# A change to a kernel

A Trainium2 kernel in Tile for eight cores. Each change is traced through the code before it is run; then its result is given, and at the end why.

## The inputs

From the reference program:

~~~python
kernel_name = 'mk_adaln_d1_jaxref_r2_9c056e'
~~~

The reference program's inputs, by name, type and shape, before any split over the cores:

~~~text
L0_attn_x: bfloat16 [8, 1024, 512]
L0_attn_wq: bfloat16 [4, 512, 128]
L0_attn_wk: bfloat16 [4, 512, 128]
L0_attn_wv: bfloat16 [4, 512, 128]
L0_attn_wo: bfloat16 [512, 512]
L0_ffn_W1: bfloat16 [512, 2048]
L0_ffn_b1: bfloat16 [2048]
L0_ffn_W2: bfloat16 [2048, 512]
L0_ffn_b2: bfloat16 [512]
L0_c: bfloat16 [8, 512]
L0_wmod: bfloat16 [512, 3072]
~~~

## The kernel

This version passes the check below. Parts that the changes do not touch are left out, as marked.

~~~python
import numpy as np
import ml_dtypes
from concourse import bass, mybir
from concourse.libnrt import (
    PhysicalAddress,
    get_dma_mask_from_physical,
    logical_to_physical_core_id,
)
AF = mybir.ActivationFunctionType
ALU = mybir.AluOpType
AX = mybir.AxisListType
BF = mybir.dt.bfloat16
F32 = mybir.dt.float32
I32 = mybir.dt.int32
P = 128
T, D, NH, DH, INTER = 1024, 512, 4, 128, 2048
RC_LO, RC_HI = 1e-25, 1e20
NT = T // P
ALL = ("core_a", "core_b", "hbm")
POOL = mybir.EngineType.Pool
PE = mybir.EngineType.PE
ACT = mybir.EngineType.Activation
DVE = mybir.EngineType.DVE
SP = mybir.EngineType.SP
def input_shard_spec():
    return {"L0_attn_x": (ALL, None, None), "L0_c": (ALL, None)}
def _rope_tables():
    half = 32
    dims = np.arange(half, dtype=np.float32)
    freqs = np.power(np.float32(10000.0), -dims / np.float32(half)).astype(np.float32)
    rad = np.arange(T, dtype=np.float32)[None, :] * freqs[:, None]
    tab = np.stack([np.cos(rad), np.sin(rad)], axis=1)
    tab = np.tile(tab, (4, 1, 1))
    return np.ascontiguousarray(tab.astype(ml_dtypes.bfloat16))
def kernel(tc, ins, outs):
    nc = tc.nc
    x_in, c_in = ins["L0_attn_x"], ins["L0_c"]
    out = outs[0]
    tab_dram = nc.inline_tensor(_rope_tables(), name="rope_tab")
    per = tc.sbuf_pool(name="per", bufs=1)
    psum = tc.psum_pool(name="psum", bufs=1)
    with per as per, psum as psum:
        def pt(shape, dt, tag, bufs, name=None):
            return psum.tile(shape, dt, tag=tag, bufs=bufs, name=name or tag)
        def mm_tile():
            return pt([P, 512], F32, "mm", 5)
        x_sb = per.tile([P, NT, D], BF, name="x_sb")
        wo_sb = per.tile([P, NH, D], BF, name="wo_sb")
        w1_sb = per.tile([P, 4, INTER], BF, name="w1_sb")
        w2_sb = per.tile([P, 16, D], BF, name="w2_sb")
        b1_raw = per.tile([P, 16], BF, name="b1_raw")
        b1_sb = per.tile([P, 16], F32, name="b1_sb")
        b2_sb = per.tile([P, D], BF, name="b2_sb")
        ident = per.tile([P, P], BF, name="ident")
        ones = per.tile([P, P], BF, name="ones")
        modc = per.tile([P, 24], F32, name="modc")
        gaB = per.tile([P, D], BF, name="gaB")
        gbB = per.tile([P, D], BF, name="gbB")
        b2g = per.tile([P, D], F32, name="b2g")
        x1 = per.tile([P, NT, D], F32, name="x1")
        oT = per.tile([P, NH, T], BF, name="oT")
        out_sb = per.tile([P, NT, D], BF, name="out_sb")
        early = tc.sbuf_pool(name="early", bufs=1)
        with early as early:
            w_raw = early.tile([P, 2, NH, 4, DH], BF, tag="PT", bufs=2, name="w_raw")
            wk_raw, wq_raw = w_raw[:, 0], w_raw[:, 1]
            wv_raw = early.tile([P, NH, 4, DH], BF, name="wv_raw")
            wmod = [per.tile([P, 4, D], BF, tag="hT", bufs=2, name="wmod0"), early.tile([P, 4, D], BF, tag="PT", bufs=2, name="wmod1")]
            c_sb = early.tile([P, 4], BF, name="c_sb")
            tab = early.tile([P, 2, T], BF, name="tab")
            xv = x_in[0].rearrange("(t p) d -> p t d", p=P)
            wmv = ins["L0_wmod"].rearrange("(p k) n -> p k n", k=4)
            def load_w(raw, nm, eng):
                eng.dma_start(out=raw, in_=ins[nm].rearrange("h (p k) e -> p h k e", k=4))
            nc.sync.dma_start(out=x_sb[:, 0:1, :], in_=xv[:, 0:1, :])
            nc.sync.dma_start(out=c_sb[:], in_=c_in[0].rearrange("(p k) -> p k", k=4))
            nc.sync.dma_start(out=x_sb[:, 1:2, :], in_=xv[:, 1:2, :])
            nc.sync.dma_start(out=x_sb[:, 2:4, :], in_=xv[:, 2:4, :])
            nc.sync.dma_start(out=wmod[0][:], in_=wmv[:, :, 0:D])
            nc.sync.dma_start(out=wmod[1][:], in_=wmv[:, :, D : 2 * D])
            load_w(wv_raw[:], "L0_attn_wv", nc.sync)
            load_w(wk_raw, "L0_attn_wk", nc.sync)
            nc.sync.dma_start(out=tab[:, :, 0:512], in_=tab_dram[:, :, 0:512])
            nc.sync.dma_start(out=x_sb[:, 4:8, :], in_=xv[:, 4:8, :])
            load_w(wq_raw, "L0_attn_wq", nc.sync)
            nc.sync.dma_start(out=tab[:, :, 512:1024], in_=tab_dram[:, :, 512:1024])
            wmod2 = per.tile([P, 4, 4 * D], BF, tag="hT", bufs=2, name="wmod2")
            nc.sync.dma_start(out=wmod2[:], in_=wmv[:, :, 2 * D : 6 * D])
            nc.sync.dma_start(out=wo_sb[:], in_=ins["L0_attn_wo"].rearrange("(h p) n -> p h n", p=P))
            nc.sync.dma_start(out=b1_raw[:], in_=ins["L0_ffn_b1"].rearrange("(p m) -> p m", m=16))
            nc.sync.dma_start(out=b2_sb[:], in_=ins["L0_ffn_b2"][:].unsqueeze(0).broadcast_to([P, D]))
            nc.sync.dma_start(out=w1_sb[:], in_=ins["L0_ffn_W1"].rearrange("(k p) n -> p k n", p=P))
            nc.sync.dma_start(out=w2_sb[:], in_=ins["L0_ffn_W2"].rearrange("(p m) n -> p m n", m=16))
            nc.gpsimd.memset(ones[:], 1.0)
            nc.gpsimd.affine_select(
                out=ident[:], in_=ones[:], pattern=[[1, P]], compare_op=ALU.is_equal,
                fill=0.0, base=0, channel_multiplier=-1,
            )
            warm = per.tile([P, 512], BF, name="warm")
            nc.gpsimd.memset(warm[:], 1.0)
            eps = early.tile([P, 1], F32, name="eps")
            nc.vector.memset(eps[:], 1e-5)
            junk = early.tile([P, 2], F32, name="junk")
            def warm_up(n):
                mp = mm_tile()
                for _ in range(n):
                    nc.tensor.matmul(mp[:], lhsT=warm[:, 0:P], rhs=warm[:], start=True, stop=True)
            sc = early.tile([P, 4], F32, name="sc")
            sc2 = early.tile([P, 4, 2], BF, name="sc2")
            def silu_c():
                nc.gpsimd.tensor_scalar(out=sc[:], in0=sc[:], scalar1=1.0, scalar2=None, op0=ALU.add)
                nc.vector.reciprocal(out=sc[:], in_=sc[:])
                nc.gpsimd.tensor_tensor(out=sc[:], in0=c_sb[:], in1=sc[:], op=ALU.mult)
                nc.gpsimd.tensor_copy(out=sc2[:, :, 0], in_=sc[:])
                nc.gpsimd.tensor_tensor(out=sc2[:, :, 1], in0=sc[:], in1=sc2[:, :, 0], op=ALU.subtract)
            def mod_cols(mp, src, col0, strided, b0, nblk):
                for b in range(b0, b0 + nblk):
                    for k in range(4):
                        if strided:
                            lhsT = src[:, k, b % 4 : b % 4 + 4 * (P - 1) + 1 : 4]
                        else:
                            lhsT = src[:, k, col0 + b * P : col0 + (b + 1) * P]
                        nc.tensor.matmul(
                            mp[:, 2 * b : 2 * b + 2], lhsT=lhsT, rhs=sc2[:, k, :],
                            start=k == 0, stop=k == 3,
                        )
            def mod_reduce(mp, dst0, nblk):
                nc.vector.tensor_reduce(
                    out=modc[:, dst0 : dst0 + nblk],
                    in_=mp[:, 0 : 2 * nblk].rearrange("p (b two) -> p b two", two=2),
                    axis=AX.X, op=ALU.add,
                )
            def newton(var, v, y, a):
                nc.vector.tensor_scalar(out=v, in0=var, scalar1=1e-5, scalar2=None, op0=ALU.add)
                nc.vector.tensor_scalar(
                    out=y.bitcast(I32), in0=v.bitcast(I32), scalar1=1, scalar2=None, op0=ALU.logical_shift_right)
                nc.vector.tensor_scalar(
                    out=y.bitcast(I32), in0=y.bitcast(I32), scalar1=-1.0, scalar2=float(0x5F3759DF),
                    op0=ALU.mult, op1=ALU.add,
                )
                for _ in range(2):
                    nc.vector.scalar_tensor_tensor(out=a, in0=y, scalar=-0.5, in1=v, op0=ALU.mult, op1=ALU.mult)
                    nc.vector.tensor_tensor(out=a, in0=a, in1=y, op=ALU.mult)
                    nc.vector.scalar_tensor_tensor(out=y, in0=a, scalar=1.5, in1=y, op0=ALU.add, op1=ALU.mult)
            def ln_stats(pool, src_fn, n, tag):
                mv = pool.tile([P, n, 2], F32, tag=tag + "mv", bufs=2, name=tag + "mv")
                for i in range(n):
                    st = pool.tile([P, 6], F32, tag=tag + "st", bufs=4, name=tag + "st")
                    nc.vector.bn_stats(out=st[:], in_=src_fn(i))
                    nc.vector.bn_aggr(out=mv[:, i, :], in_=st[:])
                v = pool.tile([P, n], F32, tag=tag + "v", bufs=2, name=tag + "v")
                y = pool.tile([P, n], F32, tag=tag + "y", bufs=2, name=tag + "y")
                a = pool.tile([P, n], F32, tag=tag + "a", bufs=2, name=tag + "a")
                newton(mv[:, :, 1], v[:], y[:], a[:])
                return mv, y
            def ln_apply(dst, src, mv, y, i):
                nc.vector.tensor_scalar(
                    out=dst, in0=src, scalar1=mv[:, i, 0:1], scalar2=y[:, i : i + 1],
                    op0=ALU.subtract, op1=ALU.mult,
                )
            xnT = per.tile([P, 4, T], BF, tag="xh", bufs=1, name="xnT")
            QT = early.tile([P, NH, T], BF, name="QT")
            KT = early.tile([P, NH, T], BF, name="KT")
            V = early.tile([P, NT, NH, DH + 2], BF, name="V")
            nc.gpsimd.memset(V[:, :, :, DH : DH + 1], 1.0)
            xns1 = {}
            mv1 = early.tile([P, NT, 2], F32, name="mv1")
            sd1 = early.tile([P, NT], F32, name="sd1")
            rs1 = early.tile([P, NT], F32, name="rs1")
            nb1 = early.tile([P, NT], F32, name="nb1")
            for g in range(2):
                xns1[g] = [per.tile([P, D], BF, tag="xn2", bufs=4, name="xn") for _ in range(4)]
            st1 = {}
            def ln1_bn(t):
                st1[t] = early.tile([P, 6], F32, tag="l1st", bufs=4, name="l1st")
                nc.vector.bn_stats(out=st1[t][:], in_=x_sb[:, t, :])
            def ln1_ag(t):
                nc.vector.bn_aggr(out=mv1[:, t, :], in_=st1[t][:])
            def ln1_sd(t0, t1):
                nc.scalar.activation(sd1[:, t0:t1], mv1[:, t0:t1, 1], AF.Sqrt, bias=eps[:, 0:1])
            def ln1_rs(t0, t1):
                nc.vector.reciprocal(out=rs1[:, t0:t1], in_=sd1[:, t0:t1])
            def ln1_apply(t, by_act):
                dst = xns1[t // 4][t % 4][:]
                if by_act:
                    nc.scalar.activation(
                        dst, x_sb[:, t, :], AF.Identity, bias=nb1[:, t : t + 1], scale=rs1[:, t : t + 1])
                else:
                    nc.vector.tensor_scalar(
                        out=dst, in0=x_sb[:, t, :], scalar1=mv1[:, t, 0:1], scalar2=rs1[:, t : t + 1],
                        op0=ALU.subtract, op1=ALU.mult,
                    )
            def ln1_tps():
                return [pt([P, 2, 512], BF, "tr", 1), pt([P, 2, 512], BF, "mm", 5)]
            def ln1_transpose(g, tps, order=(0, 1, 2, 3)):
                for i in order:
                    for k in range(4):
                        nc.tensor.transpose(
                            tps[k // 2][:, k % 2, i * P : (i + 1) * P], xns1[g][i][:, k : k + 4 * (P - 1) + 1 : 4],
                            ident[:],
                        )
            def ln1_evac(g, tps, parts=1):
                w = 512 // parts
                for part in range(parts):
                    for kk in range(2):
                        for k2 in range(2):
                            k = kk * 2 + k2
                            c0 = part * w
                            dst = xnT[:, k, g * 512 + c0 : g * 512 + c0 + w]
                            src = tps[kk][:, k2, c0 : c0 + w]
                            if kk == 0:
                                nc.vector.tensor_scalar(
                                    out=dst, in0=src, scalar1=modc[:, 4 + k : 5 + k], scalar2=modc[:, k : k + 1],
                                    op0=ALU.mult, op1=ALU.add,
                                )
                            else:
                                nc.scalar.activation(
                                    dst, src, AF.Identity, bias=modc[:, k : k + 1], scale=modc[:, 4 + k : 5 + k])
            wk_s = early.tile([P, 4, 4, P], BF, name="wk_s")
            wq_s = early.tile([P, 4, 4, P], BF, name="wq_s")
            def reorder(dst, raw, eng):
                for s in range(2):
                    eng.tensor_copy(
                        out=dst[:, :, s, :].rearrange("p k (h e) -> p k h e", h=NH),
                        in_=raw[:, :, :, s * 32 : s * 32 + 32].rearrange("p h k e -> p k h e"),
                    )
                for s in range(2):
                    eng.tensor_copy(
                        out=dst[:, :, 2 + s, :].rearrange("p k (h e) -> p k h e", h=2),
                        in_=raw[:, 2 * s : 2 * s + 2, :, 64:128].rearrange("p h k e -> p k h e"),
                    )
            def rope(dst, eo, g):
                gs = slice(g * 512, (g + 1) * 512)
                e, o = eo
                cs, sn = tab[:, 0, gs], tab[:, 1, gs]
                pr = [early.tile([P, 512], BF, tag="pr%d" % j, bufs=2, name="pr") for j in range(4)]
                nc.vector.tensor_tensor(out=pr[0][:], in0=e[:], in1=cs, op=ALU.mult)
                nc.vector.tensor_tensor(out=pr[1][:], in0=o[:], in1=sn, op=ALU.mult)
                eng = nc.gpsimd if g == 0 else nc.vector
                eng.tensor_tensor(out=pr[2][:], in0=e[:], in1=sn, op=ALU.mult)
                nc.gpsimd.tensor_tensor(out=pr[3][:], in0=o[:], in1=cs, op=ALU.mult)
                for r, (a, b, op) in enumerate(((0, 1, ALU.subtract), (2, 3, ALU.add))):
                    for h in range(NH):
                        hs = slice(32 * h, 32 * h + 32)
                        nc.vector.tensor_tensor(
                            out=dst[32 * r : 32 * r + 32, h, gs], in0=pr[a][hs, :], in1=pr[b][hs, :], op=op)
            def qk_units(dst, w, g):
                gs = slice(g * 512, (g + 1) * 512)
                eo = []
                for s in range(4):
                    mp = mm_tile()
                    for k in range(4):
                        nc.tensor.matmul(mp[:], lhsT=w[:, k, s, :], rhs=xnT[:, k, gs], start=k == 0, stop=k == 3)
                    if s < 2:
                        t = early.tile([P, 512], BF, tag="eo%d" % s, bufs=2, name="eo")
                        nc.scalar.copy(t[:], mp[:])
                        eo.append(t)
                    else:
                        for h2 in range(2):
                            nc.scalar.copy(dst[64:128, 2 * (s - 2) + h2, gs], mp[64 * h2 : 64 * h2 + 64, :])
                    yield
                    if s == 1:
                        rope(dst, eo, g)
            def v_units(g):
                for t in range(4 * g, 4 * g + 4):
                    mp = mm_tile()
                    for k in range(4):
                        nc.tensor.matmul(
                            mp[:].rearrange("p (h e) -> p h e", h=NH), lhsT=xnT[:, k, t * P : (t + 1) * P],
                            rhs=wv_raw[:, :, k, :], start=k == 0, stop=k == 3,
                        )
                    nc.scalar.copy(V[:, t, :, 0:DH], mp[:].rearrange("p (h e) -> p h e", h=NH))
                    yield
            o_tiles = {}
            PTs = {}
            rcs = early.tile([P, 2 * NT * NH // 2], F32, name="rcs")
            okt = early.tile([P, NT * NH], F32, name="okt")
            okm = early.tile([P, 1], F32, name="okm")
            okb = early.tile([P, 1], BF, name="okb")
            flag = early.tile([1, 1], I32, name="flag")
            def safe_flag():
                nc.vector.tensor_scalar(out=okt[:], in0=rcs[:], scalar1=RC_LO, scalar2=None, op0=ALU.is_ge)
                nc.vector.scalar_tensor_tensor(
                    out=okt[:], in0=rcs[:], scalar=RC_HI, in1=okt[:], op0=ALU.is_le, op1=ALU.mult)
                nc.vector.tensor_reduce(out=okm[:], in_=okt[:], axis=AX.X, op=ALU.min)
                nc.vector.tensor_copy(out=okb[:], in_=okm[:])
            def safe_count():
                op = pt([P, 2, DH + 2], F32, "o", 2)
                nc.tensor.matmul(op[0:1, 0, 0:1], lhsT=okb[:], rhs=ones[:, 0:1], start=True, stop=True)
                nc.vector.tensor_scalar(
                    out=flag[:], in0=op[0:1, 0, 0:1], scalar1=P - 0.5, scalar2=None, op0=ALU.is_lt)
            def redo_with_true_max(mp_f21):
                fa = early.tile([P, 2, T], F32, tag="PT", bufs=2, name="fa")
                fb = early.tile([P, 2, T], BF, tag="PT", bufs=2, name="fb")
                sb, rel, pb, pbT = fa[:, 0, :], fa[:, 1, :], fb[:, 0, :], fb[:, 1, :]
                sm = early.tile([P, 12], F32, name="sm")
                row0, mx, rc, y, v, a = (sm[:, i : i + 1] for i in range(6))
                st, mv = sm[:, 6:12], early.tile([P, 2], F32, name="smv")
                o = o_tiles[0][:, 0, :]
                oTt = oT[:, :, 0:P]
                nc.gpsimd.iota(rel, pattern=[[1, T]], base=0, channel_multiplier=-1, allow_small_or_imprecise_dtypes=True)
                nc.vector.memset(row0, 0.0)
                with tc.For_i(0, NT, 1) as t:
                    ts = bass.ds(t * P, P)
                    t1 = bass.ds(t, 1)
                    with tc.For_i(0, NH, 1) as h:
                        h1 = bass.ds(h, 1)
                        nc.vector.tensor_scalar(
                            out=sb, in0=rel, scalar1=row0, scalar2=-1e30 * DH, op0=ALU.is_gt, op1=ALU.mult)
                        for c in range(2):
                            cs = slice(c * 512, (c + 1) * 512)
                            mp = pt([P, 512], F32, "o", 2)
                            nc.tensor.matmul(
                                mp[:].unsqueeze(1), lhsT=QT[:, h1, ts].rearrange("p a q -> p (a q)"), rhs=KT[:, h1, cs],
                                start=True, stop=True)
                            nc.vector.tensor_tensor(out=sb[:, cs], in0=sb[:, cs], in1=mp[:], op=ALU.add)
                        nc.vector.reduce_max(out=mx, in_=sb, axis=AX.X)
                        nc.vector.tensor_scalar(out=mx, in0=mx, scalar1=-1.0 / DH, scalar2=None, op0=ALU.mult)
                        nc.scalar.activation(pb, sb, AF.Exp, scale=1.0 / DH, bias=mx)
                        tp = pt([P, NT, P], BF, "tr", 1)
                        for j in range(NT):
                            nc.tensor.transpose(tp[:, j, :], pb[:, j * P : (j + 1) * P], ident[:])
                        nc.vector.tensor_copy(out=pbT, in_=tp[:].rearrange("p j q -> p (j q)"))
                        op = pt([P, 2, DH + 2], F32, "o", 2)
                        for j in range(NT):
                            nc.tensor.matmul(
                                op[:, 0:1, 0 : DH + 1], lhsT=pbT[:, j * P : (j + 1) * P], rhs=V[:, j, h1, 0 : DH + 1],
                                start=j == 0, stop=j == NT - 1,
                            )
# ... lines 330 to 372 left out
            def attn_s(g, h, after=None):
                PT = early.tile([P, NT, 512], BF, tag="PT", bufs=2, name="PT")
# ... lines 375 to 393 left out
            def attn_pv(g, h):
                PT = PTs[g, h]
# ... lines 396 to 441 left out
            def ln2_norm(g):
                mv, y = ln_stats(per, lambda i: x1[:, g * 4 + i, :], 4, "l2")
                xns2[g] = []
                for i in range(4):
                    xn = per.tile([P, D], BF, tag="xn2", bufs=4, name="xn2")
                    ln_apply(xn[:], x1[:, g * 4 + i, :], mv, y, i)
                    xns2[g].append(xn)
# ... lines 449 to 464 left out
            def ffn1_units(g):
                if g not in hTs:
                    hTs[g] = per.tile([P, 16, 512], BF, tag="hT", bufs=2, name="hT")
# ... lines 468 to 482 left out
            f2_psum = {}
            def ffn2_units(t, c0, c1):
                hT = hTs[t // 4]
                i = t % 4
                mp = mm_tile()
                f2_psum[t] = mp
                for m in range(16):
                    nc.tensor.matmul(
                        mp[:, 0 : c1 - c0], lhsT=hT[:, m, i * P : (i + 1) * P], rhs=w2_sb[:, m, c0:c1],
                        start=m == 0, stop=m == 15,
                    )
                    if m % 4 == 3 and m < 15:
                        yield
                nc.vector.tensor_tensor(
                    out=out_sb[:, t, c0:c1], in0=mp[:, 0 : c1 - c0], in1=x1[:, t, c0:c1], op=ALU.add)
                yield
            def gate_prep(col0, nm):
                g = early.tile([P, 4], F32, tag="gt", bufs=2, name="gt")
                m = early.tile([P, 4], F32, tag="gm", bufs=2, name="gm")
                src = modc[:, col0 : col0 + 4]
                nc.vector.scalar_tensor_tensor(out=m[:], in0=src, scalar=-1.0, in1=src, op0=ALU.mult, op1=ALU.max)
                nc.vector.tensor_scalar(out=m[:], in0=m[:], scalar1=0.25, scalar2=None, op0=ALU.max)
                nc.vector.tensor_scalar(out=g[:], in0=src, scalar1=0.0, scalar2=2.0, op0=ALU.is_ge, op1=ALU.mult)
                nc.vector.scalar_tensor_tensor(out=g[:], in0=g[:], scalar=-1.0, in1=m[:], op0=ALU.add, op1=ALU.mult)
                dg = early.tile([P, 4, P], BF, tag="dg", bufs=2, name="dg")
                for kk in range(4):
                    nc.vector.tensor_scalar(
                        out=dg[:, kk, :], in0=ident[:], scalar1=g[:, kk : kk + 1], scalar2=None, op0=ALU.mult)
                return dg
            def gate_unit(dg, dst):
                mp = mm_tile()
                nc.tensor.matmul(
                    mp[:], lhsT=ones[:], rhs=dg[:].rearrange("p k e -> p (k e)"), start=True, stop=True)
                nc.scalar.copy(dst[:], mp[:])
                yield
            def run(*gens):
                for g in gens:
                    for _ in g:
                        pass
            def chain(*gens):
                for g in gens:
                    yield from g
            def take(gen, n):
                for _ in range(n):
                    next(gen)
                    yield
            def merge(main, fill, ratio, acc=0.0):
                for _ in main:
                    acc += ratio
                    while acc >= 1.0:
                        next(fill, None)
                        acc -= 1.0
            def attn_units(g, after=None, before_last=None):
                prev = None
                for h in range(NH):
                    pv = attn_pv(g, prev) if prev is not None else iter(())
                    for _ in attn_s(g, h, after):
                        next(pv, None)
                        yield
                    for _ in pv:
                        yield
                    prev = h
                if before_last is not None:
                    before_last()
                yield from attn_pv(g, prev)
            def w2_scale(m, eng):
                eng.tensor_tensor(out=w2_sb[:, m, :], in0=w2_sb[:, m, :], in1=gbB[:], op=ALU.mult)
            def add_b2g(t):
                nc.gpsimd.tensor_tensor(out=x1[:, t, :], in0=x1[:, t, :], in1=b2g[:], op=ALU.add)
            h2T = per.tile([P, 4, T], BF, tag="xh", bufs=1, name="h2T")
            o_tiles[0] = early.tile([P, 4, D], BF, name="o0")
            o_tiles[1] = early.tile([P, 4, D], BF, name="o1")
            with tc.manual_schedule(engines={PE, ACT, DVE, POOL}):
                nc.scalar.activation(junk[:, 0:1], eps[:], AF.Exp)
                nc.scalar.activation(sc[:], c_sb[:], AF.Exp, scale=-1.0)
                nc.scalar.activation(junk[:, 1:2], eps[:], AF.Sqrt)
                warm_up(13)
                ln1_bn(0)
                silu_c()
                ln1_bn(1)
                ln1_ag(0)
                ln1_ag(1)
                ln1_bn(2)
                ln1_sd(0, 2)
                ln1_bn(3)
                ln1_rs(0, 2)
                ln1_ag(2)
                nc.vector.scalar_tensor_tensor(
                    out=nb1[:, 0:2], in0=mv1[:, 0:2, 0], scalar=-1.0, in1=rs1[:, 0:2], op0=ALU.mult, op1=ALU.mult)
                ln1_ag(3)
                ln1_sd(2, 4)
                ln1_apply(0, True)
                ln1_apply(1, False)
                ln1_rs(2, 4)
                ln1_apply(2, False)
                ln1_apply(3, False)
                mp = mm_tile()
                tps = ln1_tps()
                mod_cols(mp, wmod[0], 0, True, 0, 4)
                ln1_transpose(0, tps, (1, 0))
                mod_cols(mp, wmod[1], 0, True, 4, 4)
                ln1_transpose(0, tps, (2, 3))
                warm_up(2)
                nc.scalar.activation(junk[:, 0:1], junk[:, 0:1], AF.Exp)
                mod_reduce(mp, 0, 8)
                nc.vector.tensor_scalar(out=modc[:, 4:8], in0=modc[:, 4:8], scalar1=1.0, scalar2=None, op0=ALU.add)
                ln1_evac(0, tps, 2)
                reorder(wk_s, wk_raw, nc.vector)
                run(v_units(0))
                for t in range(4, 8):
                    ln1_bn(t)
                for t in range(4, 8):
                    ln1_ag(t)
            with tc.manual_schedule(engines={PE, POOL}):
                reorder(wq_s, wq_raw, nc.gpsimd)
                newton(mv1[:, 4:8, 1], sd1[:, 4:8], rs1[:, 4:8], nb1[:, 4:8])
                for t in range(4, 8):
                    ln1_apply(t, False)
                run(qk_units(KT, wk_s, 0))
                q0 = qk_units(QT, wq_s, 0)
                next(q0)
                next(q0)
                tps = ln1_tps()
                ln1_transpose(1, tps)
                ln1_evac(1, tps)
                run(q0)
                mp = mm_tile()
                mod_cols(mp, wmod2, 0, False, 0, 16)
                k1 = qk_units(KT, wk_s, 1)
                next(k1)
                next(k1)
                dgs = {}
                def prep():
                    mod_reduce(mp, 8, 16)
                    nc.vector.tensor_scalar(
                        out=modc[:, 16:20], in0=modc[:, 16:20], scalar1=1.0, scalar2=None, op0=ALU.add)
                    dgs["a"] = gate_prep(8, "ga")
                    dgs["b"] = gate_prep(20, "gb")
                    return
                    yield
                def gate_units():
                    yield from gate_unit(dgs["a"], gaB)
                    for h in range(NH):
                        nc.vector.tensor_tensor(out=wo_sb[:, h, :], in0=wo_sb[:, h, :], in1=gaB[:], op=ALU.mult)
                    yield from gate_unit(dgs["b"], gbB)
                    nc.gpsimd.tensor_copy(out=b1_sb[:], in_=b1_raw[:])
                    nc.gpsimd.tensor_tensor(out=b2g[:], in0=b2_sb[:], in1=gbB[:], op=ALU.mult)
                v1 = v_units(1)
                kq1 = chain(k1, prep(), qk_units(QT, wq_s, 1), take(v1, 1), gate_units(), v1)
                merge(attn_units(0, None, lambda: next(kq1)), kq1, 7 / 20, 0.7)
                def after(h):
                    for m in range(2 * h, 2 * h + 2):
                        w2_scale(m, nc.gpsimd)
                a1 = attn_units(1, after)
                for n in (1, 1, 1):
                    for _ in range(n):
                        next(kq1, None)
                    next(a1)
                    if n == 1:
                        next(a1)
                ao = attn_out_units(0)
                next(ao)
                next(kq1, None)
                next(a1)
                run(kq1)
                merge(ao, a1, 1.0)
                ln2_norm(0)
                for _ in range(16):
                    next(a1, None)
                merge(ln2_units(0), a1, 4.0)
                f0 = ffn1_units(0)
# ... lines 654 to 667 left out
                unsafe = nc.values_load(
                    flag[0:1, 0:1], min_val=0, max_val=1,
                    skip_runtime_bounds_check_because="the flag is the result of a comparison, 0 or 1",
                )
                run(f0)
                f20 = ffn2_units(0, 0, D)
                f21 = ffn2_units(1, 0, D)
# ... lines 675 to 680 left out
                next(f21)
                run(l2)
                next(f21)
                for t in range(4, NT):
                    add_b2g(t)
            with tc.If(unsafe != 0, preferred_fallthrough_block=False):
                redo_with_true_max(f2_psum[1])
        late = tc.sbuf_pool(name="late", bufs=1)
        with late as late:
            gath = late.tile([P, NT, 7, D], BF, name="gath")
            chunks = [(t, 0, 512) for t in range(5)] + [(t, c, c + 256) for t in range(5, 8) for c in (0, 256)]
            with tc.collective(
                replica_groups=[list(range(8))], shared_outs=[gath[:]], sems=len(chunks)
            ) as cc:
                ov = out.rearrange("b (t p) d -> p t b d", p=P)
# ... lines 696 to 701 left out
                def send(ci):
                    t, c0, c1 = chunks[ci]
                    for arm in tc.SwitchCoreId([POOL, SP], n=256):
                        lg = arm.logical
                        r = lg % 8
                        if r == 0:
                            nc.sync.dma_start(out=ov[:, t, 0, c0:c1], in_=out_sb[:, t, c0:c1])
                            if ci == 0:
                                cc.wait_entry_barrier(synchronizes=[])
                            cc.wait_inc(cc.sems[ci], n_arr, acquire=[gath[:, t, :, c0:c1]])
                            nc.sync.dma_start(out=ov[:, t, 1:8, c0:c1], in_=gath[:, t, :, c0:c1])
                        else:
# ... lines 714 to 732 left out
~~~

## The check

Each version is built for the chip and then run in the instruction-level simulator with its race detector on. The run must end, and the outputs must be finite and agree with the reference within bounds. A version can fail by a data race, a semaphore race, a deadlock, NaN or inf, wrong values, a read of memory that it has not written, or a refusal by the build. The simulator fills memory that was never written with NaN and refuses most reads of bytes that still belong to an earlier tile. Tile gives a tile its slot at its first write; tiles of one tag take their slots in the order in which the code first writes them, while other ready work may be reordered; a deadlock over slots is found when the kernel is built. The race detector takes semaphore waits and drains, with what follows from them, as order. Queue order serves between TensorE's matmuls and transposes, except in the row-tile case below; on another engine it does not order a compute instruction's write after an earlier compute instruction's read, whatever the distance. It also counts as data races, when nothing orders them, two engines on one PSUM bank and 32-partition quadrant, reads included; two matmuls from different row tiles of one tiling mode into one bank and quadrant; and two Pool instructions in which different Q7 cores both read or both write the same 16 partitions, the cores being counted from each operand's start partition. A wait on an engine's compute instruction covers its earlier compute instructions. Most reads of SBUF or PSUM bytes last written under another tensor's name are refused, padding included.

## Change 1, to the kernel above

~~~diff
--- before.py
+++ after.py
@@ -23,7 +23,7 @@
 DVE = mybir.EngineType.DVE
 SP = mybir.EngineType.SP
 def input_shard_spec():
-    return {"L0_attn_x": (ALL, None, None), "L0_c": (ALL, None)}
+    return {"L0_attn_x": (ALL, None, None), "L0_c": (None, ALL), "L0_wmod": (ALL, None)}
 def _rope_tables():
     half = 32
     dims = np.arange(half, dtype=np.float32)
@@ -65,39 +65,43 @@
             w_raw = early.tile([P, 2, NH, 4, DH], BF, tag="PT", bufs=2, name="w_raw")
             wk_raw, wq_raw = w_raw[:, 0], w_raw[:, 1]
             wv_raw = early.tile([P, NH, 4, DH], BF, name="wv_raw")
-            wmod = [per.tile([P, 4, D], BF, tag="hT", bufs=2, name="wmod0"), early.tile([P, 4, D], BF, tag="PT", bufs=2, name="wmod1")]
-            c_sb = early.tile([P, 4], BF, name="c_sb")
+            R = D // 8
+            wmod = per.tile([R, 6 * D], BF, tag="hT", bufs=2, name="wmod")
+            c_sb = early.tile([R, 8], BF, name="c_sb")
+            part = [early.tile([P, 8, nb], F32, name="part") for nb in (8, 16)]
+            got = [early.tile([P, 8, nb], F32, name="got") for nb in (8, 16)]
             tab = early.tile([P, 2, T], BF, name="tab")
             xv = x_in[0].rearrange("(t p) d -> p t d", p=P)
-            wmv = ins["L0_wmod"].rearrange("(p k) n -> p k n", k=4)
             def load_w(raw, nm, eng):
                 eng.dma_start(out=raw, in_=ins[nm].rearrange("h (p k) e -> p h k e", k=4))
+            mod_ps = pt([P, 512], F32, "o", 2)
+            nc.scalar.dma_start(out=c_sb[:], in_=c_in.rearrange("b p -> p b"))
             nc.sync.dma_start(out=x_sb[:, 0:1, :], in_=xv[:, 0:1, :])
-            nc.sync.dma_start(out=c_sb[:], in_=c_in[0].rearrange("(p k) -> p k", k=4))
+            nc.sync.dma_start(out=wmod[:, 0 : 2 * D], in_=ins["L0_wmod"][:, 0 : 2 * D])
             nc.sync.dma_start(out=x_sb[:, 1:2, :], in_=xv[:, 1:2, :])
             nc.sync.dma_start(out=x_sb[:, 2:4, :], in_=xv[:, 2:4, :])
-            nc.sync.dma_start(out=wmod[0][:], in_=wmv[:, :, 0:D])
-            nc.sync.dma_start(out=wmod[1][:], in_=wmv[:, :, D : 2 * D])
-            load_w(wv_raw[:], "L0_attn_wv", nc.sync)
-            load_w(wk_raw, "L0_attn_wk", nc.sync)
-            nc.sync.dma_start(out=tab[:, :, 0:512], in_=tab_dram[:, :, 0:512])
-            nc.sync.dma_start(out=x_sb[:, 4:8, :], in_=xv[:, 4:8, :])
-            load_w(wq_raw, "L0_attn_wq", nc.sync)
-            nc.sync.dma_start(out=tab[:, :, 512:1024], in_=tab_dram[:, :, 512:1024])
-            wmod2 = per.tile([P, 4, 4 * D], BF, tag="hT", bufs=2, name="wmod2")
-            nc.sync.dma_start(out=wmod2[:], in_=wmv[:, :, 2 * D : 6 * D])
-            nc.sync.dma_start(out=wo_sb[:], in_=ins["L0_attn_wo"].rearrange("(h p) n -> p h n", p=P))
-            nc.sync.dma_start(out=b1_raw[:], in_=ins["L0_ffn_b1"].rearrange("(p m) -> p m", m=16))
-            nc.sync.dma_start(out=b2_sb[:], in_=ins["L0_ffn_b2"][:].unsqueeze(0).broadcast_to([P, D]))
-            nc.sync.dma_start(out=w1_sb[:], in_=ins["L0_ffn_W1"].rearrange("(k p) n -> p k n", p=P))
-            nc.sync.dma_start(out=w2_sb[:], in_=ins["L0_ffn_W2"].rearrange("(p m) n -> p m n", m=16))
+            nc.sync.dma_start(out=wmod[:, 2 * D : 6 * D], in_=ins["L0_wmod"][:, 2 * D : 6 * D])
+            def more_loads():
+                wv = ins["L0_attn_wv"].rearrange("h (p k) e -> p h k e", k=4)
+                nc.sync.dma_start(out=wv_raw[:, 0:2], in_=wv[:, 0:2])
+                nc.sync.dma_start(out=wv_raw[:, 2:4], in_=wv[:, 2:4])
+                load_w(wk_raw, "L0_attn_wk", nc.sync)
+                nc.sync.dma_start(out=tab[:, :, 0:512], in_=tab_dram[:, :, 0:512])
+                nc.sync.dma_start(out=x_sb[:, 4:8, :], in_=xv[:, 4:8, :])
+                load_w(wq_raw, "L0_attn_wq", nc.sync)
+                nc.sync.dma_start(out=tab[:, :, 512:1024], in_=tab_dram[:, :, 512:1024])
+                nc.sync.dma_start(out=wo_sb[:], in_=ins["L0_attn_wo"].rearrange("(h p) n -> p h n", p=P))
+                nc.sync.dma_start(out=b1_raw[:], in_=ins["L0_ffn_b1"].rearrange("(p m) -> p m", m=16))
+                nc.sync.dma_start(out=b2_sb[:], in_=ins["L0_ffn_b2"][:].unsqueeze(0).broadcast_to([P, D]))
+                nc.sync.dma_start(out=w1_sb[:], in_=ins["L0_ffn_W1"].rearrange("(k p) n -> p k n", p=P))
+                nc.sync.dma_start(out=w2_sb[:], in_=ins["L0_ffn_W2"].rearrange("(p m) n -> p m n", m=16))
             nc.gpsimd.memset(ones[:], 1.0)
             nc.gpsimd.affine_select(
                 out=ident[:], in_=ones[:], pattern=[[1, P]], compare_op=ALU.is_equal,
                 fill=0.0, base=0, channel_multiplier=-1,
             )
             warm = per.tile([P, 512], BF, name="warm")
-            nc.gpsimd.memset(warm[:], 1.0)
+            nc.vector.memset(warm[:], 1.0)
             eps = early.tile([P, 1], F32, name="eps")
             nc.vector.memset(eps[:], 1e-5)
             junk = early.tile([P, 2], F32, name="junk")
@@ -105,31 +109,42 @@
                 mp = mm_tile()
                 for _ in range(n):
                     nc.tensor.matmul(mp[:], lhsT=warm[:, 0:P], rhs=warm[:], start=True, stop=True)
-            sc = early.tile([P, 4], F32, name="sc")
-            sc2 = early.tile([P, 4, 2], BF, name="sc2")
+            sc = early.tile([R, 8], F32, name="sc")
+            sc2 = early.tile([R, 8, 2], BF, name="sc2")
             def silu_c():
-                nc.gpsimd.tensor_scalar(out=sc[:], in0=sc[:], scalar1=1.0, scalar2=None, op0=ALU.add)
+                nc.vector.tensor_scalar(out=sc[:], in0=sc[:], scalar1=1.0, scalar2=None, op0=ALU.add)
                 nc.vector.reciprocal(out=sc[:], in_=sc[:])
                 nc.gpsimd.tensor_tensor(out=sc[:], in0=c_sb[:], in1=sc[:], op=ALU.mult)
                 nc.gpsimd.tensor_copy(out=sc2[:, :, 0], in_=sc[:])
                 nc.gpsimd.tensor_tensor(out=sc2[:, :, 1], in0=sc[:], in1=sc2[:, :, 0], op=ALU.subtract)
-            def mod_cols(mp, src, col0, strided, b0, nblk):
+            def mod_cols(b0, nblk):
                 for b in range(b0, b0 + nblk):
-                    for k in range(4):
-                        if strided:
-                            lhsT = src[:, k, b % 4 : b % 4 + 4 * (P - 1) + 1 : 4]
-                        else:
-                            lhsT = src[:, k, col0 + b * P : col0 + (b + 1) * P]
-                        nc.tensor.matmul(
-                            mp[:, 2 * b : 2 * b + 2], lhsT=lhsT, rhs=sc2[:, k, :],
-                            start=k == 0, stop=k == 3,
-                        )
-            def mod_reduce(mp, dst0, nblk):
+                    if b < 8:
+                        c0 = (b // 4) * D + b % 4
+                        lhsT = wmod[:, c0 : c0 + 4 * (P - 1) + 1 : 4]
+                    else:
+                        lhsT = wmod[:, b * P : (b + 1) * P]
+                    nc.tensor.matmul(
+                        mod_ps[:, 16 * b : 16 * b + 16], lhsT=lhsT, rhs=sc2[:].rearrange("p s two -> p (s two)"),
+                        start=True, stop=True,
+                    )
+            def mod_send(cx, i):
+                b0, nblk = (0, 8) if i == 0 else (8, 16)
                 nc.vector.tensor_reduce(
-                    out=modc[:, dst0 : dst0 + nblk],
-                    in_=mp[:, 0 : 2 * nblk].rearrange("p (b two) -> p b two", two=2),
+                    out=part[i][:].rearrange("p s b -> p b s"),
+                    in_=mod_ps[:, 16 * b0 : 16 * (b0 + nblk)].rearrange("p (b s two) -> p b s two", s=8, two=2),
                     axis=AX.X, op=ALU.add,
                 )
+                inc = cx.remote_dma_broadcast_einops(
+                    got[i][:], part[i][:], remote_sem=cx.sems[i], rearrange="R p S b -> S p R b")
+                cx.wait_inc(cx.sems[i], inc, acquire=[got[i][:]])
+            def mod_sum(i):
+                b0, nblk = (0, 8) if i == 0 else (8, 16)
+                nc.vector.tensor_reduce(
+                    out=modc[:, b0 : b0 + nblk], in_=got[i][:].rearrange("p r b -> p b r"), axis=AX.X, op=ALU.add)
+                sc0 = 4 if i == 0 else 16
+                nc.vector.tensor_scalar(
+                    out=modc[:, sc0 : sc0 + 4], in0=modc[:, sc0 : sc0 + 4], scalar1=1.0, scalar2=None, op0=ALU.add)
             def newton(var, v, y, a):
                 nc.vector.tensor_scalar(out=v, in0=var, scalar1=1e-5, scalar2=None, op0=ALU.add)
                 nc.vector.tensor_scalar(
@@ -199,9 +214,9 @@
                             tps[k // 2][:, k % 2, i * P : (i + 1) * P], xns1[g][i][:, k : k + 4 * (P - 1) + 1 : 4],
                             ident[:],
                         )
-            def ln1_evac(g, tps, parts=1):
+            def ln1_evac(g, tps, parts=1, only=None):
                 w = 512 // parts
-                for part in range(parts):
+                for part in range(parts) if only is None else (only,):
                     for kk in range(2):
                         for k2 in range(2):
                             k = kk * 2 + k2
@@ -261,8 +276,20 @@
                     yield
                     if s == 1:
                         rope(dst, eo, g)
-            def v_units(g):
-                for t in range(4 * g, 4 * g + 4):
+            def v_by_halves(t0, n):
+                mps = [mm_tile() for _ in range(n)]
+                for hs in (slice(0, 2), slice(2, 4)):
+                    for i in range(n):
+                        t = t0 + i
+                        for k in range(4):
+                            nc.tensor.matmul(
+                                mps[i][:].rearrange("p (h e) -> p h e", h=NH)[:, hs, :],
+                                lhsT=xnT[:, k, t * P : (t + 1) * P], rhs=wv_raw[:, hs, k, :], start=k == 0, stop=k == 3,
+                            )
+                        if hs.start == 2:
+                            nc.scalar.copy(V[:, t, :, 0:DH], mps[i][:].rearrange("p (h e) -> p h e", h=NH))
+            def v_units(t0, t1):
+                for t in range(t0, t1):
                     mp = mm_tile()
                     for k in range(4):
                         nc.tensor.matmul(
@@ -552,43 +579,52 @@
             h2T = per.tile([P, 4, T], BF, tag="xh", bufs=1, name="h2T")
             o_tiles[0] = early.tile([P, 4, D], BF, name="o0")
             o_tiles[1] = early.tile([P, 4, D], BF, name="o1")
-            with tc.manual_schedule(engines={PE, ACT, DVE, POOL}):
+            with (
+                tc.collective(
+                    replica_groups=[list(range(8))], shared_outs=[got[0][:], got[1][:]], sems=2
+                ) as cx,
+                tc.manual_schedule(engines={PE, ACT, DVE, POOL}),
+            ):
                 nc.scalar.activation(junk[:, 0:1], eps[:], AF.Exp)
                 nc.scalar.activation(sc[:], c_sb[:], AF.Exp, scale=-1.0)
                 nc.scalar.activation(junk[:, 1:2], eps[:], AF.Sqrt)
-                warm_up(13)
+                warm_up(7)
+                silu_c()
                 ln1_bn(0)
-                silu_c()
+                mod_cols(0, 8)
+                nc.scalar.copy(wv_raw[0:1, 0, 0, 0:1], mod_ps[0:1, 0:1])
+                more_loads()
                 ln1_bn(1)
+                mod_send(cx, 0)
                 ln1_ag(0)
                 ln1_ag(1)
-                ln1_bn(2)
                 ln1_sd(0, 2)
-                ln1_bn(3)
                 ln1_rs(0, 2)
-                ln1_ag(2)
                 nc.vector.scalar_tensor_tensor(
                     out=nb1[:, 0:2], in0=mv1[:, 0:2, 0], scalar=-1.0, in1=rs1[:, 0:2], op0=ALU.mult, op1=ALU.mult)
+                ln1_apply(0, True)
+                ln1_apply(1, False)
+                warm_up(3)
+                mod_cols(8, 16)
+                tps = ln1_tps()
+                ln1_transpose(0, tps, (1, 0))
+                ln1_bn(2)
+                mod_sum(0)
+                ln1_evac(0, tps, 2, 0)
+                ln1_bn(3)
+                ln1_ag(2)
                 ln1_ag(3)
                 ln1_sd(2, 4)
-                ln1_apply(0, True)
-                ln1_apply(1, False)
                 ln1_rs(2, 4)
                 ln1_apply(2, False)
                 ln1_apply(3, False)
-                mp = mm_tile()
-                tps = ln1_tps()
-                mod_cols(mp, wmod[0], 0, True, 0, 4)
-                ln1_transpose(0, tps, (1, 0))
-                mod_cols(mp, wmod[1], 0, True, 4, 4)
+                v_by_halves(0, 2)
                 ln1_transpose(0, tps, (2, 3))
-                warm_up(2)
                 nc.scalar.activation(junk[:, 0:1], junk[:, 0:1], AF.Exp)
-                mod_reduce(mp, 0, 8)
-                nc.vector.tensor_scalar(out=modc[:, 4:8], in0=modc[:, 4:8], scalar1=1.0, scalar2=None, op0=ALU.add)
-                ln1_evac(0, tps, 2)
+                ln1_evac(0, tps, 2, 1)
+                mod_send(cx, 1)
                 reorder(wk_s, wk_raw, nc.vector)
-                run(v_units(0))
+                run(v_units(2, 4))
                 for t in range(4, 8):
                     ln1_bn(t)
                 for t in range(4, 8):
@@ -606,16 +642,12 @@
                 ln1_transpose(1, tps)
                 ln1_evac(1, tps)
                 run(q0)
-                mp = mm_tile()
-                mod_cols(mp, wmod2, 0, False, 0, 16)
                 k1 = qk_units(KT, wk_s, 1)
                 next(k1)
                 next(k1)
                 dgs = {}
                 def prep():
-                    mod_reduce(mp, 8, 16)
-                    nc.vector.tensor_scalar(
-                        out=modc[:, 16:20], in0=modc[:, 16:20], scalar1=1.0, scalar2=None, op0=ALU.add)
+                    mod_sum(1)
                     dgs["a"] = gate_prep(8, "ga")
                     dgs["b"] = gate_prep(20, "gb")
                     return
@@ -627,7 +659,7 @@
                     yield from gate_unit(dgs["b"], gbB)
                     nc.gpsimd.tensor_copy(out=b1_sb[:], in_=b1_raw[:])
                     nc.gpsimd.tensor_tensor(out=b2g[:], in0=b2_sb[:], in1=gbB[:], op=ALU.mult)
-                v1 = v_units(1)
+                v1 = v_units(4, 8)
                 kq1 = chain(k1, prep(), qk_units(QT, wq_s, 1), take(v1, 1), gate_units(), v1)
                 merge(attn_units(0, None, lambda: next(kq1)), kq1, 7 / 20, 0.7)
                 def after(h):
~~~

### Trace

1. Hunks in order.
 - Shard spec: `L0_c` becomes (None, ALL), `L0_wmod` (ALL, None). Each core holds c as [8,64] and wmod as [64,3072].
 - Inputs: `wmod` is one tile [64,3072] under tag "hT". `c_sb` is [64,8]. `part` and `got` are two tiles each from list comprehensions in `early` (bufs=1), sizes [P,8,8] and [P,8,16] F32. `mod_ps` takes one PSUM "o" slot. The later loads move into `more_loads`.
 - `warm` memset moves to DVE.
 - `sc`, `sc2` become [64,8] and [64,8,2]. `mod_cols`, `mod_send`, `mod_sum` are rewritten, with a remote broadcast on `cx.sems[i]`.
 - `ln1_evac` gains `only`. `v_by_halves` is new; `v_units` takes a range.
 - The first manual schedule sits inside a new collective with `shared_outs=[got[0][:], got[1][:]]`, and is reordered.
 - Second schedule: old `mod_cols`, `mod_reduce` go; `mod_sum(1)` comes in.

2. Is the arithmetic the same sum? Core r has rows 64r..64r+63 of wmod and the same 64 entries of c for all eight samples. Block b=0 takes columns 0,4,..,508; b=5 gives c0=512+1; b=8 takes 1024..1151; b=23 takes 2944..3071. The old code's `wmod2` block b' started at 1024+128b', stored at modc column 8+b'. These match. Output columns are 16b..16b+15, so the last ends at 384, within one 512-column bank. The reduce reads `(b s two)` with s=8, two=2, giving part[p,s,b]. The broadcast "R p S b -> S p R b" hands sample S to core S, and `mod_sum` adds over r. The +1 columns 4:8 and 16:20 are the old ones. Values are right.

3. PSUM bank of `mod_ps`: can PE write while DVE or ACT reads? Each of the 24 matmuls is a group of its own (`start=True, stop=True`), so clearing the bank's bits, which the Trainium skill's PSUM page says leaves data alone, loses nothing. `nc.scalar.copy(wv_raw[0:1, 0, 0, 0:1], mod_ps[0:1, 0:1])` and the first reduce read it, then `mod_cols(8, 16)` writes other columns. All three are accesses of one tile, and Tile serializes same-bank pairs of two engines within a tensor. Closed. K=64 operands all start at partition 0, so only one row tile is used.

4. Does `v_by_halves` damage a group? For mps[0]: half 0, four matmuls to columns 0:256, ended; then half 1 starts and clears bits of the whole bank. Half 0 is already complete, its data stay. The ACT copy follows the second half. xnT columns 0:256 come from `ln1_evac(0, tps, 2, 0)`, transposes 1 and 0. Part 1 follows transposes 2 and 3. Closed.

5. PSUM slots: "mm" first writes are warm_up(7), warm_up(3), tps[1], then two V tiles: five tiles in five slots. `v_units(2, 4)` reuses the two warm slots, whose only accessors are finished matmuls. "o" has one slot held by `mod_ps` until `mod_send(cx, 1)`'s reduce, before attention. Nothing circular here.

6. First writers. `wv_raw`'s one element is written by ACT from a written PSUM word, then the DMA overwrites it. This makes that load wait. `sc` is written by ACT before silu. `sc2` both halves are written before matmul. `wmod` in "hT" (6 KiB in a 16 KiB slot) is last read in `mod_cols(8, 16)`, before any hT. PT loses wmod1; w_raw then the PT tiles use it as before. No unwritten byte is read. GpSimd touches no PSUM.

7. The slots of `part` and `got`. `[early.tile([P, 8, nb], F32, name="got") for nb in (8, 16)]` gives no tag and no bufs; the pool has bufs=1. The default tag is the tile's name, and tiles of one tag share the bufs slots, sized to the largest. So got[0] and got[1] share one 512-byte slot, as do the two parts. Elsewhere, persistent untagged tiles have separate names (`o0`, `o1`).

8. Does sharing harm `part`? part[0] is written by the first reduce and read by the first send; part[1] is written in `mod_send(cx, 1)`, later in DVE order. Its slot is released when the first send has read it. That only serializes; harmless.

9. Does it harm `got`? The collective lists both: `shared_outs=[got[0][:], got[1][:]]`. Peers write these buffers, so both must hold their places from the entry, before the first broadcast. got[0] is released only after its last accessor, the reduce in `mod_sum(0)`, which waits for `cx.wait_inc(cx.sems[0], ...)`, itself after entry. If the entry takes a slot for got[1], it waits for got[0]'s release, which waits for the entry. That is a cycle over one slot.

10. Suppose instead that got[1] gets its slot only at its own send. Then a fast core, after its `mod_sum(0)`, can broadcast part[1] into a peer's slot where that peer's `mod_sum(0)` still reads got[0]; `cx.sems[0]` tells only of arrivals, not of the peer's read. That would be a race on the same bytes. Either way the shared slot is unsafe; the printed `shared_outs` with both makes the cycle come first, at build.

11. Remaining places. The DVE order: mod_send(0)'s reduce, LN of tiles 0 and 1, bn(2), then `mod_sum(0)`; it needs nothing later on DVE. `mod_sum(1)` sits in `prep`, after `mod_send(cx, 1)`. ACT's `ln1_sd(2, 4)` comes after the evacuation, with stats from DVE's later lines; no loop. The tail of `send` and other left-out lines are not touched.

12. Weighing: arithmetic, banks and accumulation close. The fault most likely met first is the single "got" slot demanded by two buffers alive at once, expected as a slot deadlock at build. A race is the second reading; the remaining doubt is whether the builder derives the tag from the repeated name.

Verdict before the run: it deadlocks (chance of passing: 36 in 100).

### Result

The version deadlocked.

~~~text
concourse.bass_interp.DeadlockException: Deadlock detected!
Tile got_126 (needed by I-172, InstRemoteDMABroadcastHostgenTriggerAnt from kernel.py::583) is waiting for a slot of tag 'got' (without tag= or offset=, a tile's tag is its name) of pool 'early' (bufs=1); all of that tag's slots are held by got_125.
If the tiles on a line above must be live at the same time, raise bufs= for their tag or give some of them another tag.
Core 0, ins I-218, InstRemoteDMABroadcastHostgenTriggerAnt from kernel.py::138 deadlocked waiting for instruction I-172, InstRemoteDMABroadcastHostgenTriggerAnt from kernel.py::583 to complete in instruction I-218
Core 0, ins I-219, InstRemoteWaitInc from kernel.py::140 deadlocked waiting for instruction I-218, InstRemoteDMABroadcastHostgenTriggerAnt from kernel.py::138 to complete in instruction I-219
Core 0, ins I-219, InstRemoteWaitInc from kernel.py::140 deadlocked waiting for instruction I-172, InstRemoteDMABroadcastHostgenTriggerAnt from kernel.py::583 to start in instruction I-219
Core 0, ins I-259, InstTensorReduce from kernel.py::143 deadlocked waiting for instruction I-219, InstRemoteWaitInc from kernel.py::140 to complete in instruction I-259
Core 0, ins I-260, InstTensorScalarPtr from kernel.py::146 deadlocked waiting for instruction I-259, InstTensorReduce from kernel.py::143 to complete in instruction I-260
Core 0, ins I-261, InstTensorScalarPtr from kernel.py::227 deadlocked waiting for instruction I-260, InstTensorScalarPtr from kernel.py::146 to complete in instruction I-261
Core 0, ins I-261, InstTensorScalarPtr from kernel.py::227 deadlocked waiting for instruction I-259, InstTensorReduce from kernel.py::143 to complete in instruction I-261
Core 0, ins I-262, InstTensorScalarPtr from kernel.py::227 deadlocked waiting for instruction I-260, InstTensorScalarPtr from kernel.py::146 to complete in instruction I-262
[cut]
~~~

## Trying a fix

Steps 7 and 9 found this fault. The message's got_126, needed by I-172 at kernel.py::583, is got[1], and got_125 is got[0], both in `shared_outs` and both under tag 'got' of pool 'early' (bufs=1). The repair must give both a place at once; part, serialized by step 8, gets separate names too.

~~~diff
--- before.py
+++ after.py
@@ -69,6 +69,6 @@
             wmod = per.tile([R, 6 * D], BF, tag="hT", bufs=2, name="wmod")
             c_sb = early.tile([R, 8], BF, name="c_sb")
-            part = [early.tile([P, 8, nb], F32, name="part") for nb in (8, 16)]
-            got = [early.tile([P, 8, nb], F32, name="got") for nb in (8, 16)]
+            part = [early.tile([P, 8, nb], F32, name="part%d" % nb) for nb in (8, 16)]
+            got = [early.tile([P, 8, nb], F32, name="got%d" % nb) for nb in (8, 16)]
             tab = early.tile([P, 2, T], BF, name="tab")
             xv = x_in[0].rearrange("(t p) d -> p t d", p=P)
~~~

With four names, each buffer has its own tag and slot, so the collective's entry can hold both receive buffers without waiting for the reduce in `mod_sum(0)`. The cost is at most 512 bytes more per partition over the two pairs, and the change freed larger tiles such as the strip of `c_sb` and `wmod1`. The remaining risk is a second fault hidden by the deadlock: the slot order of the left-out lines, or the remote writes and semaphores of the new collective. Chance of passing: 70 in 100.

The patched version passed the check.

The run confirms that the separate names end the deadlock, and the check finds no second fault behind it; the patched version was not run on a chip. The patch cures the fault and adds no order. It gives up 512 bytes per partition; renaming `part` was not tested alone. "the change freed larger tiles such as the strip of `c_sb` and `wmod1`" is false: `c_sb` grew from 8 to 16 bytes per partition, and `wmod1` shared tag "PT", whose slots keep their size.

## Why change 1 failed

The deciding rule is in the message: a tile without `tag=` or `offset=` takes its name as its tag, and tiles of one tag that must be live together need that many slots. Before the change the kernel had neither buffer and no collective at its start, so no instruction there needed two tiles of one single-slot tag at once.

On a chip. The build stops while the instructions are being ordered, so no program exists and nothing reaches a chip.

The trace in hindsight. Steps 7 and 9 decided the case and hold. Step 9's "If the entry takes a slot for got[1]" was an assumption about the builder. The result settles it, along with step 12's doubt about the tag coming from the repeated name. Step 10's race assumed a later slot for got[1], which did not occur; the patched version lacks it, since the two buffers have separate slots. Step 8's view of `part` agrees with the message's silence but was not run alone.

To carry over. When a change creates more tiles of one tag than the tag has slots, the tag being the name where neither `tag=` nor `offset=` is given, check whether they must be live together, for example because a collective lists them all in `shared_outs`. Follow the release of each tile that holds a slot to see whether it waits, directly or through others, on the instruction that needs the next slot.
